# A change to a kernel

A Trainium2 kernel in Tile for eight cores. Each change is traced through the code before it is run; then its result is given, and at the end why.

## The inputs

From the reference program:

~~~python
kernel_name = 'mk_adj_preln_d1_adj_r2_39692c'
_drawn_inputs = setup_float32
def setup_float32(seed: int=0):
    np.random.seed(seed)
    _w = jnp.asarray
    def _rec_inputs():
        import jax
        import jax.numpy as jnp
        _gk = jax.random.key(0)
        x = -0.001547 + 1.001 * jax.random.normal(jax.random.fold_in(_gk, 1), (64, 128, 128), jnp.float32)
        _w = (1.0 + jnp.arange(128, dtype=jnp.float32)) ** (-0.5)
        _w = _w / _w.mean()
        _pij = jnp.clip(0.125 * _w[:, None] * _w[None, :], 0.0, 1.0)
        _a = jax.random.uniform(jax.random.fold_in(_gk, 2), (64, 128, 128)) < _pij
        _a = jnp.logical_or(_a, jnp.swapaxes(_a, -1, -2))
        _a = jnp.logical_or(_a, jnp.eye(128, dtype=bool))
        _af = _a.astype(jnp.float32)
        _af = _af * jax.random.uniform(jax.random.fold_in(_gk, 3), (64, 128, 128), jnp.float32, 0.05, 4.99997)
        adj = _af
        return (x, adj)
    x, adj = _rec_inputs()
    def _L0_gnn_setup():
        import jax, jax.numpy as jnp
        import numpy as np
        B, N, NAB, NF, NG = (8, 128, 128, 128, 64)
        CUTOFF = 5.0
        LN2 = float(np.log(2.0))
        def ssp(x):
            return jax.nn.softplus(x) - LN2
        key = jax.random.key(0)
        ks = jax.random.split(key, 12)
        r = jax.random.normal(ks[0], (B, N, NAB), dtype=jnp.float32)
        e = jax.random.uniform(ks[1], (B, N, N), dtype=jnp.float32) * CUTOFF
        A = (jax.random.uniform(ks[2], (B, N, N)) < 0.3).astype(jnp.float32)
        s = 0.05
        W1 = jax.random.normal(ks[3], (NF, NG), dtype=jnp.float32) * s
        b1 = jnp.zeros((NF,), jnp.float32)
        W2 = jax.random.normal(ks[4], (NF, NF), dtype=jnp.float32) * s
        b2 = jnp.zeros((NF,), jnp.float32)
        Wa = jax.random.normal(ks[5], (NF, NAB), dtype=jnp.float32) * s
        Wd1 = jax.random.normal(ks[6], (NAB, NF), dtype=jnp.float32) * s
        bd1 = jnp.zeros((NAB,), jnp.float32)
        Wd2 = jax.random.normal(ks[7], (NAB, NAB), dtype=jnp.float32) * s
        bd2 = jnp.zeros((NAB,), jnp.float32)
        return {'r': r, 'e': e, 'A': A, 'W1': W1, 'b1': b1, 'W2': W2, 'b2': b2, 'Wa': Wa, 'Wd1': Wd1, 'bd1': bd1, 'Wd2': Wd2, 'bd2': bd2}
    _L0_gnn_all = _L0_gnn_setup()
    _L0_gnn_in = {k: v for k, v in _L0_gnn_all.items() if k in ('W1', 'b1', 'W2', 'b2', 'Wa', 'Wd1', 'bd1', 'Wd2', 'bd2')}
    del _L0_gnn_all
    return {'x': x, 'adj': adj, 'L0_gnn_W1': _L0_gnn_in['W1'], 'L0_gnn_b1': _L0_gnn_in['b1'], 'L0_gnn_W2': _L0_gnn_in['W2'], 'L0_gnn_b2': _L0_gnn_in['b2'], 'L0_gnn_Wa': _L0_gnn_in['Wa'], 'L0_gnn_Wd1': _L0_gnn_in['Wd1'], 'L0_gnn_bd1': _L0_gnn_in['bd1'], 'L0_gnn_Wd2': _L0_gnn_in['Wd2'], 'L0_gnn_bd2': _L0_gnn_in['bd2']}
def setup_float32(seed=0):
    import zlib
    import numpy as np
    out = dict(_drawn_inputs(seed))
    spreads = {'L0_gnn_b1': (0.0, 0.1),
     'L0_gnn_b2': (0.0, 0.1),
     'L0_gnn_bd1': (0.0, 0.346),
     'L0_gnn_bd2': (0.0, 0.1)}
    factors = {}
    for name, (base, spread) in spreads.items():
        noise = np.random.default_rng([zlib.crc32(name.encode()), seed]).standard_normal(out[name].shape)
        drawn = base * np.exp(spread * noise) if base else spread * noise
        out[name] = jnp.asarray(drawn.astype(out[name].dtype))
    for name, factor in factors.items():
        out[name] = (out[name] * factor).astype(out[name].dtype)
    return out
def setup_inputs():
    return {k: jnp.asarray(v).astype(jnp.bfloat16) for k, v in setup_float32(0).items()}
~~~

## The kernel

This version passes the check below. Parts that the changes do not touch are left out, as marked.

~~~python
import contextlib
import math
import numpy as np
import ml_dtypes
from concourse import mybir
import concourse.bass as bass
AF = mybir.ActivationFunctionType
OP = mybir.AluOpType
BF = mybir.dt.bfloat16
F32 = mybir.dt.float32
I32 = mybir.dt.int32
ET = mybir.EngineType
NB = 8
LN2 = math.log(2.0)
WIDTH = 5.0 / 63.0
GSCALE = math.sqrt(0.5) / WIDTH
MAGIC = 8388608.0
CH = 7
NG = 5
NS = NG * CH
NV = NG * 128
TARGET = 105000
IF_EXTRA = 60000
ZS = (4, (1,))
PHASES = (17,)
ACT_SQ = ()
class Plan:
    LAT = {"T": 200, "A": 210, "V": 150, "G": 150, "D": 0}
    def __init__(self, rings, target):
        self.ops, self.wr, self.rings, self.target = [], {}, rings, target
        self.users, self.avail = {}, {}
    def arrive(self, tok, t):
        self.avail[tok] = t
    def op(self, engs, fn, rd=(), wr=(), ring=(), mode=None, after=(), extra=0):
        i = len(self.ops)
        deps = {}
        for t in rd:
            for w in self.wr.get(t, ()):
                deps[w] = True
            if t not in self.wr and t not in self.avail:
                raise KeyError(t)
            self.users.setdefault(t, []).append(i)
        for a in after:
            deps.setdefault(a, False)
        for t in wr:
            self.wr.setdefault(t, []).append(i)
            self.users.setdefault(t, []).append(i)
        base = max([self.avail.get(t, 0) for t in rd], default=0)
        for r, t, off in ring:
            if i not in self.users.setdefault(t, []):
                self.users[t].append(i)
        self.ops.append(dict(engs=engs, fn=fn, deps=deps, ring=ring, mode=mode, base=base, extra=extra, i=i))
        return i
    def run(self, ifop):
# ... lines 55 to 66 left out
        free = {"T": 0, "A": 0, "V": 0, "G": 0}
# ... lines 68 to 74 left out
        def dep_time(i, e):
            t = ops[i]["base"]
            for d, data in ops[i]["deps"].items():
                if not data:
                    t = max(t, start[d])
                elif eng[d] == e:
                    t = max(t, fin[d] + (0 if e == "T" else 110))
                else:
                    t = max(t, fin[d] + self.LAT[eng[d]])
            return t
# ... lines 85 to 100 left out
        while ready:
# ... lines 102 to 121 left out
            for c in cand:
                s, i, e, d = c
                if s + d > fast[i] and s + d > self.target - (tail[i] - min(ops[i]["engs"].values())):
                    continue
                keep.append(c)
            smin = min(keep)[0]
            e0 = min(keep)[2]
            pick = [c for c in keep if c[2] == e0 and c[0] <= smin + 120]
            s, i, e, d = max(pick, key=lambda c: (tail[c[1]], -c[0]))
            if i == ifop:
                for x in free:
# ... lines 133 to 147 left out
        assert len(order) == n
        order.sort(key=lambda i: (start[i], i))
        self.start, self.fin, self.eng = start, fin, eng
        return order
def input_shard_spec():
    return {
        "x": (("core_a", "core_b", "hbm"), None, None),
        "adj": (("core_a", "core_b", "hbm"), None, None),
    }
def kernel(tc, ins, outs):
# ... lines 158 to 172 left out
    fc_np = np.zeros((128, 8), np.float32)
    fc_np[:, 0:NG] = 16.0 * (7 - 128.0 * np.arange(NG)[None])
    fc_np[:, NG] = -GSCALE * WIDTH * (ar % 64)
    fc_d = nc.inline_tensor(fc_np, name="cst_f32")
    sel_np = np.zeros((128, 2 * CH, 64), np.float32)
    for k in range(2 * CH):
        sel_np[(k // CH) * 8 + k % CH, k, :] = 1.0
    sel_d = nc.inline_tensor(sel_np.reshape(128, 2 * CH * 64).astype(bf), name="cst_sel")
    PARTS = ((0,), (1, 2), (3, 4))
    NSB = 38
    P = Plan({"mm": 2, "z": 3, "y": 1, "key": 6, "gt": 10, "hs": 4, "o": 8, "zs": 2, "sq": 4, "sq2": 3, "ch": 1, "S": NSB, "r0": 2,
              "rT": 2}, TARGET)
    with (
        tc.sbuf_pool(name="const", bufs=1) as cp,
        tc.sbuf_pool(name="scat", bufs=NSB) as sp,
        tc.sbuf_pool(name="hbuf", bufs=3) as hp,
        tc.psum_pool(name="psA", bufs=2) as psA,
        tc.psum_pool(name="psZ", bufs=3) as psZ,
        tc.psum_pool(name="psY", bufs=1) as psY,
        tc.manual_schedule(engines={ET.PE, ET.Activation, ET.DVE, ET.Pool}),
    ):
        E = {"T": nc.tensor, "A": nc.scalar, "V": nc.vector, "G": nc.gpsimd}
        def copy(e, dst, src):
            (nc.scalar.copy if e == "A" else E[e].tensor_copy)(dst, src)
        warm = cp.tile([128, 1], BF, name="warm")
        nc.vector.memset(warm[:], 0.0)
        ones = cp.tile([128, 128], BF, name="ones")
        nc.vector.memset(ones[:], 1.0)
        adjN = [cp.tile([128, 4, 128], BF, name=f"adjN{gm}") for gm in range(2)]
        cst = cp.tile([128, 384], BF, name="cst")
        cst2 = cp.tile([128, 640], BF, name="cst2")
        fc = cp.tile([128, 8], F32, name="fc")
# ... lines 205 to 208 left out
        nc.scalar.dma_start(out=cst2[:], in_=cst_d[:, 384:1024])
        nc.scalar.activation(warm[:], warm[:], AF.Derivative_Erf)
        xN = cp.tile([128, NB, 128], BF, name="xN")
        nc.sync.dma_start(out=xN[:], in_=x.rearrange("b i j -> i b j"))
        wraw = cp.tile([128, 5, 128], BF, name="wraw")
# ... lines 214 to 217 left out
        sel = cp.tile([128, 2 * CH * 64], BF, name="sel")
        nc.sync.dma_start(out=sel[:], in_=sel_d[:, :])
        bcol = cp.tile([128, 2], BF, name="bcol")
        for n, k in enumerate(("b1", "bd1")):
            nc.sync.dma_start(out=bcol[:, n : n + 1], in_=ins["L0_gnn_" + k].rearrange("(p o) -> p o", o=1))
        brow = cp.tile([1, 2, 128], BF, name="brow")
        for n, k in enumerate(("b2", "bd2")):
            nc.sync.dma_start(out=brow[:, n, :], in_=ins["L0_gnn_" + k].rearrange("(o f) -> o f", o=1))
        xR = cp.tile([128, 2, 512], BF, name="xR")
# ... lines 227 to 239 left out
        goff = fc[:, 0:NG]
        offb = fc[:, NG : NG + 1]
        iota = cp.tile([128, NV], F32, name="iota")
        X = [cp.tile([128, 4, 256], BF, name=f"X{gm}") for gm in range(2)]
        Pm = [cp.tile([128, NV], BF, name=f"Pm{b}") for b in range(NB)]
        nz = [cp.tile([128, 4, 128], BF, name=f"nz{gm}") for gm in range(2)]
        nch, nm1, nsq, nmid, b16, tot, ovf, sd, vv = (
            cp.tile([128, NB], F32, name=k) for k in ("nch", "nm1", "nsq", "nmid", "b16", "tot", "ovf", "sd", "vv")
        )
        nchb = cp.tile([128, NB], BF, name="nchb")
        rel = cp.tile([128, NB, NG], BF, name="rel")
        novf = cp.tile([128, 1], F32, name="novf")
        keep = cp.tile([128, 1], F32, name="keep")
        novi = cp.tile([128, 1], I32, name="novi")
        st = cp.tile([128, NB, 6], F32, name="st")
        mv = cp.tile([128, NB, 2], F32, name="mv")
        kc = [[cp.tile([128, 4, len(p), 8], F32, name=f"kc{gm}_{n}") for n, p in enumerate(PARTS)] for gm in range(2)]
        Dm = [[cp.tile([128, 4, 128], BF, name=f"Dm{gm}_{g}") for g in range(NG)] for gm in range(2)]
        A2P = [[cp.tile([128, 4, 128], BF, name=f"A2P{gm}_{g}") for g in range(NG)] for gm in range(2)]
        eT = [[cp.tile([128, 4, 128], BF, name=f"eT{gm}_{n}") for n in range(len(PARTS))] for gm in range(2)]
        part_of = {g: (n, p.index(g)) for n, p in enumerate(PARTS) for g in p}
        bc = cp.tile([128, 2], F32, name="bc")
        wT = cp.tile([128, 5, 128], BF, name="wT")
        W1T, W2T, WaT, Wd1T, Wd2T = (wT[:, n, :] for n in range(5))
        brep = cp.tile([128, 2, 128], F32, name="brep")
        xb = cp.tile([128, 2, 4, 128], F32, name="xb")
        iot = xb[:].rearrange("p g k e -> p (g k e)")[:, 0:NV].bitcast(I32)
        rf, rfb, A2T = (
            [cp.tile([128, 4, 128], BF, name=f"{k}{gm}") for gm in range(2)] for k in ("rf", "rfb", "A2T")
        )
        rfP = [[cp.tile([128, 4, 128], BF, name=f"rfP{gm}_{g}") for g in range(NG)] for gm in range(2)]
        yden = cp.tile([128, 2, 512], BF, name="yden")
        every = [cp.tile([128, 8, 512], BF, name=f"every{gm}") for gm in range(2)]
        H = {}
        P.op({"G": 606}, lambda e: nc.gpsimd.iota(iot, pattern=[[1, NV]], base=0, channel_multiplier=0), wr=["iot"])
        P.op({"G": 656, "V": 400}, lambda e: E[e].tensor_copy(iota[:], iot), rd=["iot"], wr=["iota"])
        for gm in range(2):
            for n in range(len(PARTS)):
                P.op({"G": 455}, lambda e, gm=gm, n=n: nc.gpsimd.memset(eT[gm][n][:], 0.0), wr=[f"eT0{gm}{n}"])
        P.op({"G": 125}, lambda e: nc.gpsimd.tensor_copy(bc[:], bcol[:]), rd=["bcol"], wr=["bc"])
        P.op({"G": 881}, lambda e: nc.gpsimd.memset(yden[:], 0.0), wr=["yden"])
        def startup(gm):
            bs = slice(4 * gm, 4 * gm + 4)
            def t_nz(e):
                nc.vector.tensor_scalar(nz[gm][:], adjN[gm][:], 0.0, None, OP.not_equal)
            P.op({"V": 202}, t_nz, [f"adj{gm}"], [f"nz{gm}"])
            def t_dg(e):
                H["dg", gm] = psZ.tile([128, 4], F32, name="dg", tag="z")
                for b4 in range(4):
                    nc.tensor.matmul(
                        H["dg", gm][:, b4 : b4 + 1], nz[gm][:, b4, :], ones[:, 0:1], start=True, stop=True
                    )
            P.op({"T": 110}, t_dg, [f"nz{gm}"], [("dg", gm)], [("z", ("dg", gm), 0)])
            def t_nch(e):
                nc.vector.tensor_scalar(nch[:, bs], H["dg", gm][:], float(CH // 2), 1.0 / CH, OP.add, OP.mult)
                nc.vector.tensor_scalar(nch[:, bs], nch[:, bs], MAGIC, None, OP.add)
                nc.vector.tensor_scalar(nchb[:, bs], nch[:, bs], MAGIC, None, OP.subtract)
            P.op({"V": 470}, t_nch, [("dg", gm)], [f"nchb{gm}"])
            def t_dc(e):
                H["dc", gm] = psA.tile([128, 4, 128], F32, name="dc", tag="mm")
                for b4 in range(4):
                    nc.tensor.matmul(H["dc", gm][:, b4, :], nz[gm][:, b4, :], Upm, start=True, stop=True)
            P.op({"T": 430}, t_dc, [f"nz{gm}", "cst"], [("dc", gm)], [("mm", ("dc", gm), 0)])
            def t_aT(e):
                H["aT", gm] = psA.tile([128, 4, 128], BF, name="aT", tag="mm")
                for b4 in range(4):
                    nc.tensor.transpose(H["aT", gm][:, b4, :], adjN[gm][:, b4, :], ident)
            P.op({"T": 430}, t_aT, [f"adj{gm}", "cst"], [("aT", gm)], [("mm", ("aT", gm), 0)])
            def t_ch(e):
                H["ch", gm] = cp.tile([128, 4, 128], F32, name="ch")
                nc.scalar.activation(H["ch", gm][:], H["dc", gm][:], AF.Copy, bias=MAGIC + 52.0, scale=1.0 / CH)
            P.op({"A": 478}, t_ch, [("dc", gm)], [("ch", gm)], [("ch", ("ch", gm), 0)])
            def t_X0(e):
                copy(e, X[gm][:, :, 0:128], H["aT", gm][:])
            P.op({"A": 478, "V": 331}, t_X0, [("aT", gm)], [f"Xe{gm}"])
            def t_A2T(e):
                if e == "A":
                    nc.scalar.activation(A2T[gm][:], H["aT", gm][:], AF.Square)
                else:
                    E[e].tensor_tensor(A2T[gm][:], X[gm][:, :, 0:128], X[gm][:, :, 0:128], OP.mult)
            P.op({"V": 335, "G": 1107}, t_A2T, [f"Xe{gm}"], [f"A2T{gm}"])
            def t_bps(e):
                t = H["bps", gm] = psZ.tile([128, 2, 4], F32, name="bps", tag="z")
                nc.tensor.matmul(t[:, 0, :], Ust, nchb[:, bs], start=True, stop=True)
                nc.tensor.matmul(t[:, 1, :], ones[:], nchb[:, bs], start=True, stop=True)
            P.op({"T": 60}, t_bps, [f"nchb{gm}", "cst"], [("bps", gm)], [("z", ("bps", gm), 0)])
            def t_n1(e):
                nc.vector.tensor_scalar(nm1[:, bs], nchb[:, bs], -1.0, None, OP.add)
                nc.vector.tensor_tensor(nsq[:, bs], nchb[:, bs], nchb[:, bs], OP.mult)
            P.op({"V": 150}, t_n1, [f"nchb{gm}"], [f"nm1{gm}"])
            def t_mid(e):
                t = H["bps", gm]
                nc.vector.scalar_tensor_tensor(nmid[:, bs], t[:, 0, :], -2.0, nm1[:, bs], OP.mult, OP.subtract)
            P.op({"V": 75}, t_mid, [("bps", gm), f"nm1{gm}"], [f"nmid{gm}"])
            def t_b16(e):
                nc.vector.tensor_scalar(b16[:, bs], H["bps", gm][:, 0, :], 16.0, None, OP.mult)
                nc.vector.tensor_copy(tot[:, bs], H["bps", gm][:, 1, :])
            P.op({"V": 140}, t_b16, [("bps", gm)], [f"b16{gm}"])
            def t_rel(e):
                nc.vector.tensor_tensor(
                    rel[:, bs, :], b16[:, bs].unsqueeze(2).to_broadcast([128, 4, NG]),
                    goff.unsqueeze(1).to_broadcast([128, 4, NG]), OP.add,
                )
            P.op({"V": 85}, t_rel, [f"b16{gm}", "fc"], [f"rel{gm}"])
            def t_ord1(e):
                nc.vector.tensor_scalar(H["ch", gm][:], H["ch", gm][:], MAGIC, 9.0, OP.subtract, OP.mult)
            P.op({"V": 335}, t_ord1, [("ch", gm)], [("ch9", gm)])
            def t_ord2(e):
                nc.vector.tensor_tensor(X[gm][:, :, 128:256], H["ch", gm][:], H["dc", gm][:], OP.add)
            P.op({"V": 602}, t_ord2, [("ch9", gm), ("ch", gm), ("dc", gm)], [f"Xw{gm}"])
            for lo, hi, da, dv in ((0, 128, 293, 163), (128, NV, 613, 263)):
                for b in range(4 * gm, 4 * gm + 4):
                    def t_sq(e, b=b, lo=lo, hi=hi):
                        t = H["sq", b, lo] = cp.tile([128, hi - lo], BF, name=f"sq{min(lo, 1)}", bufs=3 if lo else 4)
                        nc.scalar.activation(t[:], iota[:, lo:hi], AF.Square, bias=nmid[:, b : b + 1], scale=2.0)
                    rg = "sq" if lo == 0 else "sq2"
                    P.op({"A": da}, t_sq, ["iota", f"nmid{gm}"], [("sq", b, lo)], [(rg, ("sq", b, lo), 0)])
                    def t_hot(e, b=b, lo=lo, hi=hi):
                        nc.vector.tensor_scalar(
                            Pm[b][:, lo:hi], H["sq", b, lo][:], nsq[:, b : b + 1], None, OP.is_lt
                        )
                    P.op({"V": dv}, t_hot, [("sq", b, lo), f"nm1{gm}"], [f"Pm{b}{lo}"])
        startup(0)
        startup(1)
        def t_ovf(e):
            nc.vector.tensor_scalar(ovf[:], tot[:], NV + 0.5, None, OP.is_gt, OP.add, accum_out=novf[:])
            nc.vector.tensor_scalar(keep[:], novf[:], 0.5, None, OP.is_lt)
            nc.vector.tensor_copy(novi[:], novf[:])
        P.op({"V": 460}, t_ovf, ["b160", "b161"], ["ovf"])
# ... lines 369 to 371 left out
        def t_seed(e):
            nc.vector.tensor_scalar(vv[:], mv[:, :, 1], 1e-5, None, OP.add)
            nc.vector.tensor_scalar(sd[:].bitcast(I32), vv[:].bitcast(I32), 1, None, OP.logical_shift_right)
            nc.vector.tensor_scalar(sd[:].bitcast(I32), sd[:].bitcast(I32), -1.0, float(0x5F3759DF), OP.mult, OP.add)
        P.op({"V": 470}, t_seed, [f"mv{b}" for b in range(NB)], ["sd_"])
        def t_newton(e):
            for _ in range(3):
                nt = cp.tile([128, NB], F32, name="nt")
                nc.gpsimd.tensor_tensor(nt[:], sd[:], sd[:], OP.mult)
                nc.gpsimd.tensor_tensor(nt[:], nt[:], vv[:], OP.mult)
                nc.gpsimd.tensor_scalar(nt[:], nt[:], -0.5, 1.5, OP.mult, OP.add)
                nc.gpsimd.tensor_tensor(sd[:], sd[:], nt[:], OP.mult)
        P.op({"G": 3100}, t_newton, ["sd_"], ["sd"])
        def t_w(e):
            H["wps"] = psZ.tile([128, 5, 128], BF, name="wps", tag="z")
            for n in range(5):
                nc.tensor.transpose(H["wps"][:, n, :], wraw[:, n, :], ident)
        P.op({"T": 330}, t_w, ["wraw", "cst"], ["wps"], [("z", "wps", 0)])
        def t_w1(e):
            nc.scalar.activation(wT[:, 0, :], H["wps"][:, 0, :], AF.Copy, scale=math.sqrt(math.pi) / 2.0)
        P.op({"A": 158}, t_w1, ["wps"], ["W1"])
        P.op({"A": 478, "V": 331}, lambda e: copy(e, wT[:, 1:5, :], H["wps"][:, 1:5, :]), ["wps"], ["W"])
        def t_bpp(e):
            bpp = H["bpp"] = psZ.tile([128, 2, 128], F32, name="bpp", tag="z")
            for n, wt in enumerate((W2T, Wd2T)):
                nc.tensor.matmul(bpp[:, n, :], nln2[0], wt, start=True, stop=False)
                nc.tensor.matmul(bpp[:, n, :], nln2[1], wt, start=False, stop=False)
                nc.tensor.matmul(bpp[:, n, :], ones[0:1, :], brow[0:1, n, :], start=False, stop=True)
        P.op({"T": 600}, t_bpp, ["W", "brow", "cst2"], ["bpp"], [("z", "bpp", 0)])
        P.op({"A": 264, "V": 331}, lambda e: copy(e, brep[:], H["bpp"][:]), ["bpp"], ["brep"])
        for gm in range(2):
            bs = slice(4 * gm, 4 * gm + 4)
            def t_norm(e, gm=gm):
                t = H["r0", gm] = cp.tile([128, 4, 128], BF, name="r0", bufs=2)
                for b4 in range(4):
                    b = 4 * gm + b4
                    nc.vector.tensor_scalar(
                        t[:, b4, :], xN[:, b, :], mv[:, b, 0:1], sd[:, b : b + 1], OP.subtract, OP.mult
                    )
            P.op({"V": 410}, t_norm, ["xN", "sd"] + [f"mv{b}" for b in range(NB)], [("r0", gm)], [("r0", ("r0", gm), 0)])
            def t_rT(e, gm=gm):
                t = H["ptx", gm] = psZ.tile([128, 4, 128], BF, name="ptx", tag="z")
                for b4 in range(4):
                    nc.tensor.transpose(t[:, b4, :], H["r0", gm][:, b4, :], ident)
            P.op({"T": 264}, t_rT, [("r0", gm)], [("ptx", gm)], [("z", ("ptx", gm), 0)])
            def t_relu(e, gm=gm):
                t = H["rT", gm] = cp.tile([128, 4, 128], BF, name="rT", bufs=2)
                if e == "A":
                    nc.scalar.activation(t[:], H["ptx", gm][:], AF.Relu)
                else:
                    nc.vector.tensor_scalar(t[:], H["ptx", gm][:], 0.0, None, OP.max)
            P.op({"A": 478, "V": 331}, t_relu, [("ptx", gm)], [("rT", gm)], [("rT", ("rT", gm), 0)])
            def t_prf(e, gm=gm):
                t = H["prf", gm] = psZ.tile([128, 4, 128], F32, name="prf", tag="z")
                for b4 in range(4):
                    nc.tensor.matmul(t[:, b4, :], H["rT", gm][:, b4, :], WaT, start=True, stop=True)
            P.op({"T": 264}, t_prf, [("rT", gm), "W"], [("prf", gm)], [("z", ("prf", gm), 0)])
            P.op({"A": 478, "V": 598}, lambda e, gm=gm: copy(e, rf[gm][:], H["prf", gm][:]), [("prf", gm)], [f"rf{gm}"])
            def t_rfb(e, gm=gm):
                E[e].tensor_tensor(
                    rfb[gm][:], rf[gm][:], brep[:, 0, :].unsqueeze(1).to_broadcast([128, 4, 128]), OP.mult
                )
            P.op({"V": 602, "G": 1107}, t_rfb, [f"rf{gm}", "brep"], [f"rfb{gm}"])
            def t_xb(e, gm=gm):
                E[e].tensor_tensor(
                    xb[:, gm], xR[:, gm].rearrange("p (k e) -> p k e", k=4),
                    brep[:, 1, :].unsqueeze(1).to_broadcast([128, 4, 128]), OP.add,
                )
            P.op({"V": 602, "G": 1107}, t_xb, ["xR", "brep"], [f"xb{gm}"])
        def dense(gm):
            yd = psY.tile([128, 4, 128], F32, name="yd", tag="y")
            pd = psA.tile([128, 2, 512], F32, name="pd", tag="mm")
            z = psZ.tile([128, 4, 128], F32, name="zd", tag="z")
            gd = cp.tile([128, 512], BF, name="gd")
            hd = cp.tile([128, 512], BF, name="hd")
            od = cp.tile([128, 4, 128], BF, name="od")
            with tc.For_i(0, 128) as pp:
                i = bass.ds(pp, 1)
                nc.tensor.matmul(
                    pd[:, 0, :], ident[:, i].to_broadcast([128, 128]), adjN[gm][:], start=True, stop=True
                )
                nc.scalar.activation(gd[:], pd[:, 0, :], AF.Derivative_Erf, bias=offb, scale=GSCALE)
                nc.tensor.matmul(pd[:, 1, :], W1T[0:64, :], gd[0:64, :], start=True, stop=True)
                nc.scalar.activation(hd[:], pd[:, 1, :], AF.Softplus, bias=bc[:, 0:1])
                for b4 in range(4):
                    nc.tensor.matmul(z[:, b4, :], hd[:, 128 * b4 : 128 * b4 + 128], W2T, start=True, stop=True)
                nc.vector.tensor_tensor(od[:], z[:], rf[gm][:], OP.mult)
                for b4 in range(4):
                    nc.tensor.matmul(yd[:, b4, i], od[:, b4, :], A2T[gm][:, b4, i], start=True, stop=True)
            for b4 in range(4):
                nc.tensor.matmul(z[:, b4, :], rfb[gm][:, b4, :], A2T[gm][:, b4, :], start=True, stop=True)
            yv = yden[:, gm, :].rearrange("p (b i) -> p b i", b=4)
            nc.vector.tensor_copy(yv, z[:])
            nc.vector.tensor_tensor(yv, yd[:], yv, OP.add)
        def t_if(e):
            flag = nc.values_load(novi[0:1, 0:1], min_val=0, max_val=NB)
            with tc.If(flag > 0):
                for gm in range(2):
                    dense(gm)
        def gather(gm, g):
            n, gi = part_of[g]
            lo = 0 if g == 0 else 128
            for bp in range(2):
                bs = slice(2 * bp, 2 * bp + 2)
                key, pg = ("key", gm, g, bp), ("pg", gm, g, bp)
                def views(t):
                    return t[:].rearrange("p b i -> p (b i)").bitcast(BF).rearrange("p (b i t) -> p b i t", b=2, t=2)
                def t_pg(e, bp=bp, pg=pg):
                    t = H[pg] = psZ.tile([128, 2, 2, 128], F32, name="pg", tag="z")
                    pm = [Pm[4 * gm + 2 * bp + bb][:, 128 * g : 128 * g + 128] for bb in range(2)]
                    for bb in range(2):
                        nc.tensor.matmul(
                            t[:, :, bb, :], pm[bb], X[gm][:, 2 * bp + bb, :].rearrange("p (k i) -> p k i", k=2),
                            start=bb == 0, stop=False,
                        )
                    for bb in range(2):
                        b = 4 * gm + 2 * bp + bb
                        nc.tensor.matmul(
                            t[:, 1, bb, :], pm[bb], rel[:, b, g : g + 1].to_broadcast([128, 128]),
                            start=False, stop=False,
                        )
                    nc.tensor.matmul(t[:, 1], rowl, rowr, start=False, stop=True)
                b0 = 4 * gm + 2 * bp
                P.op({"T": 600}, t_pg, [f"Xe{gm}", f"Xw{gm}", f"rel{gm}", "cst2", f"Pm{b0}{lo}", f"Pm{b0 + 1}{lo}"],
                     [pg], [("z", pg, 0)])
                def t_key(e, key=key, pg=pg):
                    t = H[key] = cp.tile([128, 2, 128], F32, name="key", bufs=6)
                    nc.vector.tensor_scalar(
                        t[:].bitcast(I32), H[pg][:, 1].bitcast(I32), -2147483648, None, OP.bitwise_or
                    )
                P.op({"V": 331}, t_key, [pg], [("k0", key)], [("key", key, 0)])
                def t_low(e, key=key, pg=pg):
                    copy(e, views(H[key])[:, :, :, 0], H[pg][:, 0])
                P.op({"A": 264}, t_low, [("k0", key), pg], [key])
                def t_sq(e, key=key, pg=pg, bs=bs):
                    kv = views(H[key])
                    if e == "A":
                        nc.scalar.activation(A2P[gm][g][:, bs, :], H[pg][:, 0], AF.Square)
                    else:
                        E[e].tensor_tensor(A2P[gm][g][:, bs, :], kv[:, :, :, 0], kv[:, :, :, 0], OP.mult)
                if (gm, g, bp) in ACT_SQ:
                    P.op({"A": 264}, t_sq, [pg], [f"A2P{gm}{g}"])
                else:
                    P.op({"V": 331, "G": 681}, t_sq, [key], [f"A2P{gm}{g}"])
                for bb in range(2):
                    def t_max(e, key=key, bp=bp, bb=bb):
                        nc.vector.max(kc[gm][n][:, 2 * bp + bb, gi, :], H[key][:, bb, :])
                    P.op({"V": 202}, t_max, [key], [f"kc{gm}{n}"])
                def t_dm(e, key=key, bs=bs):
                    copy(e, Dm[gm][g][:, bs, :], views(H[key])[:, :, :, 1])
                P.op({"V": 331, "G": 336, "A": 264}, t_dm, [key], [f"Dm{gm}{g}"])
        def etrans(gm, n):
            m = 8 * len(PARTS[n])
            def t_pt(e):
                t = H["pt", gm, n] = psZ.tile([m, 4, 128], BF, name="pt", tag="z")
                for b4 in range(4):
                    ev = kc[gm][n][:, b4].rearrange("p g s -> p (g s)").bitcast(BF)
                    nc.tensor.transpose(t[:, b4, :], ev.rearrange("p (s t) -> p s t", t=2)[:, :, 0], ident)
            P.op({"T": 264}, t_pt, [f"kc{gm}{n}"], [("pt", gm, n)], [("z", ("pt", gm, n), 0)])
            P.op({"A": 478, "V": 331}, lambda e: copy(e, eT[gm][n][0:m], H["pt", gm, n][:]),
                 [("pt", gm, n), f"eT0{gm}{n}"], [f"eT{gm}{n}"])
        def gather_rf(gm, g):
            lo = 0 if g == 0 else 128
            def t_pf(e):
                t = H["pf", gm, g] = psZ.tile([128, 4, 128], F32, name="pf", tag="z")
                for b4 in range(4):
                    nc.tensor.matmul(
                        t[:, b4, :], Pm[4 * gm + b4][:, 128 * g : 128 * g + 128], rf[gm][:, b4, :],
                        start=True, stop=True,
                    )
# ... lines 542 to 545 left out
        for gm in range(2):
# ... lines 547 to 552 left out
        def part_units(gm):
            u = []
            for n, p in enumerate(PARTS):
                u += [((gm, n, s), (gm, n, s + 1)) for s in range(0, len(p) * CH - 1, 2)]
            return u
# ... lines 558 to 560 left out
        NU = len(units)
        def slot_of(t):
            gm, n, s = t
            return gm, PARTS[n][s // CH], s % CH
        last = {}
        def chain(kind, i):
            a = [last[kind]] if kind in last else []
            last[kind] = i
            return a
        def unit_group(us, phase):
            key = ("gt", us[0])
            def t_pa(e):
                t = H["pa", us[0]] = psA.tile([128, 2, 512], F32, name="pa", tag="mm")
                for d, u in enumerate(us):
                    (ga, na, sa), (gb, nb, sb) = units[u]
                    if ga == gb:
                        nc.tensor.matmul(
                            t[:, d, :], sel[:, 64 * sa : 64 * sa + 128], eT[ga][na][:].rearrange("p b v -> p (b v)"),
                            start=True, stop=True,
                        )
                    else:
                        for h, (gg, nn, ss) in enumerate(units[u]):
                            nc.tensor.matmul(
                                t[64 * h : 64 * h + 64, d, :], sel[:, 64 * ss : 64 * ss + 64],
                                eT[gg][nn][:].rearrange("p b v -> p (b v)"), start=True, stop=True,
                                tile_position=(0, 64 * h),
                            )
            toks = sorted({f"eT{t[0]}{t[1]}" for u in us for t in units[u]})
            i = P.op({"T": 262 * len(us)}, t_pa, ["sel"] + toks, [("pa", us[0])], [("mm", ("pa", us[0]), 0)],
                     after=([last["pa"]] if "pa" in last else []) + phase)
            last["pa"] = i
            def t_g(e):
                t = H[key] = cp.tile([128, 2, 512], BF, name="gt", bufs=10)
                nc.scalar.activation(
                    t[:, 0 : len(us), :], H["pa", us[0]][:, 0 : len(us), :], AF.Derivative_Erf, bias=offb, scale=GSCALE
                )
            return P.op({"A": 144 + 427 * len(us)}, t_g, [("pa", us[0]), "fc"], [key], [("gt", key, 0)],
                        mode="erf", after=phase)
        def expand(us, phase):
            gk = ("gt", us[0])
            def t_ph(e):
                for u in us:
                    H["ph", u] = psA.tile([128, 2, 512], F32, name="ph", tag="mm")
                for d, u in enumerate(us):
                    for h in range(2):
                        sl = slice(64 * h, 64 * h + 64)
                        nc.tensor.matmul(H["ph", u][:, h, :], W1T[sl, :], H[gk][sl, d, :], start=True, stop=True)
            i = P.op({"T": 110 + 290 * len(us)}, t_ph, [gk, "W1"], [("ph", u) for u in us],
                     [("mm", ("ph", u), 350 * d) for d, u in enumerate(us)], after=([last["ph"]] if "ph" in last else []) + phase)
            last["ph"] = i
            res = []
            for u in us:
                def t_sp(e, u=u):
                    H["hs", u] = hp.tile([128, 2, 512], BF, name="hs", bufs=4)
                    nc.scalar.activation(H["hs", u][:], H["ph", u][:], AF.Softplus, bias=bc[:, 0:1])
                res.append(P.op({"A": 998}, t_sp, [("ph", u), "bc"], [("hs", u)], [("hs", ("hs", u), 0)], mode="sp",
                                after=phase))
            return res
        def slot(u, h):
            t = units[u][h]
            gm, g, s = slot_of(t)
            zt, ot = ("z", t), ("o", t)
            def t_eq(e):
                H["S", t] = sp.tile([128, 4, 128], BF, name="S")
                nc.vector.tensor_scalar(H["S", t][:], Dm[gm][g][:], -1.0 - s, None, OP.is_equal)
# ... lines 626 to 628 left out
            def t_mul(e):
                E[e].tensor_tensor(H["S", t][:], H["S", t][:], A2P[gm][g][:], OP.mult)
            P.op({"V": 335, "G": 1107}, t_mul, [("eq", t), f"A2P{gm}{g}"], [("S", t)])
            def t_z(e):
                H[zt] = psZ.tile([128, 4, 128], F32, name="z", tag="z")
                for b4 in range(4):
                    nc.tensor.matmul(
                        H[zt][:, b4, :], H["hs", u][:, h, 128 * b4 : 128 * b4 + 128], W2T, start=True, stop=True
                    )
            i = P.op({"T": 264}, t_z, [("hs", u), "W", f"rfP{gm}{g}"], [zt], [("z", zt, 0)], after=[last["z"]] if "z" in last else [])
            last["z"] = i
            oc = [last["o"]] if "o" in last else []
            if (2 * u + h) % ZS[0] in ZS[1]:
                def t_zs(e):
                    H["zs", t] = hp.tile([128, 4, 128], BF, name="zs", bufs=2)
                    nc.scalar.copy(H["zs", t][:], H[zt][:])
                P.op({"A": 478}, t_zs, [zt], [("zs", t)], [("zs", ("zs", t), 0)])
                def t_o(e):
                    H[ot] = hp.tile([128, 4, 128], BF, name="o", bufs=8)
                    nc.vector.tensor_tensor(H[ot][:], H["zs", t][:], rfP[gm][g][:], OP.mult)
                P.op({"V": 335}, t_o, [("zs", t), f"rfP{gm}{g}"], [ot], [("o", ot, 0)], after=oc)
            else:
                def t_o(e):
                    H[ot] = hp.tile([128, 4, 128], BF, name="o", bufs=8)
                    nc.vector.tensor_tensor(H[ot][:], H[zt][:], rfP[gm][g][:], OP.mult)
                P.op({"V": 602}, t_o, [zt, f"rfP{gm}{g}"], [ot], [("o", ot, 0)], after=oc)
            last["o"] = len(P.ops) - 1
            def t_y(e):
                if ("y", gm) not in H:
                    y = H["y", gm] = psY.tile([128, 4, 128], F32, name="yps", tag="y")
                    for b4 in range(4):
                        nc.tensor.matmul(y[:, b4, :], rfb[gm][:, b4, :], A2T[gm][:, b4, :], start=b4 == 0, stop=False)
                    H["cnt", gm] = 0
                H["cnt", gm] += 1
                for b4 in range(4):
                    nc.tensor.matmul(
                        H["y", gm][:, b4, :], H[ot][:, b4, :], H["S", t][:, b4, :],
                        start=False, stop=H["cnt", gm] == NS and b4 == 3,
                    )
            first = gm not in ycount
            ycount[gm] = ycount.get(gm, 0) + 1
            i = P.op({"T": 528 if first else 264}, t_y, [ot, ("S", t)] + ([f"rfb{gm}", f"A2T{gm}"] + [("ysb", 0)] * gm if first else []),
                     [("y", gm)], [("y", ("y", gm), 0)] if first else [],
                     after=[last[("y", gm)]] if ("y", gm) in last else [])
            last[("y", gm)] = i
        ycount = {}
        def finish(gm):
            def t_ysb(e):
                H["ysb", gm] = cp.tile([128, 4, 128], BF, name="ysb", bufs=2)
                nc.vector.scalar_tensor_tensor(
                    H["ysb", gm][:], H["y", gm][:], keep[:], yden[:, gm, :].rearrange("p (b i) -> p b i", b=4),
                    OP.mult, OP.add,
                )
            P.op({"V": 663}, t_ysb, [("y", gm), "IF"], [("ysb", gm)])
            def t_y1(e):
                H["y1", gm] = psZ.tile([128, 4, 128], F32, name="y1", tag="z")
                nc.tensor.matmul(H["y1", gm][:], Wd1T, H["ysb", gm][:], start=True, stop=True)
            P.op({"T": 262}, t_y1, [("ysb", gm)], [("y1", gm)], [("z", ("y1", gm), 0)])
            def t_s(e):
                H["s", gm] = cp.tile([128, 4, 128], BF, name="s", bufs=2)
                nc.scalar.activation(H["s", gm][:], H["y1", gm][:], AF.Softplus, bias=bc[:, 1:2])
            P.op({"A": 571}, t_s, [("y1", gm), "bc"], [("s", gm)], mode="sp", after=erfs[-1])
            def t_y2(e):
                y2 = H["y2", gm] = psZ.tile([128, 4, 128], F32, name="y2", tag="z")
                sv = H["s", gm][:].rearrange("p b (i k) -> p b i k", k=4)
                for k in range(4):
                    for b4 in range(4):
                        nc.tensor.matmul(
                            y2[32 * b4 : 32 * b4 + 32, k, :], sv[:, b4, :, k], Wd2T,
                            start=True, stop=True, tile_position=(0, 32 * b4),
                        )
            P.op({"T": 500}, t_y2, [("s", gm)], [("y2", gm)], [("z", ("y2", gm), 0)])
            def t_mine(e):
                H["mine", gm] = cp.tile([128, 4, 128], BF, name=f"mine{gm}")
                nc.vector.tensor_tensor(H["mine", gm][:], H["y2", gm][:], xb[:, gm], OP.add)
            P.op({"V": 602}, t_mine, [("y2", gm), f"xb{gm}"], [("mine", gm)])
            def t_send(e):
                with tc.collective(replica_groups=[list(range(8))], shared_outs=[every[gm][:]], sems=1) as cc:
                    (recv,) = cc.sems
                    cc.remote_dma_broadcast_einops(
                        every[gm][:], H["mine", gm][:].rearrange("p k e -> p (k e)"), remote_sem=recv,
                        repeat="R p f -> S p R f",
                    )
                    cc.wait_inc(recv, 16, acquire=[every[gm][:]])
                nc.sync.dma_start(
                    out=out.rearrange("(r g b) (i k) e -> g (b i) r (k e)", r=8, g=2, k=4)[gm], in_=every[gm][:]
                )
            P.op({"G": 1500}, t_send, [("mine", gm)], [("sent", gm)], extra=(18000, 9000)[gm])
        rds = ["ovf", "W", "W1", "bc", "fc", "yden", "adj0", "adj1"]
        rds += [f"{k}{gm}" for k in ("rf", "rfb", "A2T") for gm in range(2)]
        ifop = P.op({"T": 0}, t_if, rds, ["IF"], [("mm", "IFm", 0), ("z", "IFz", 0), ("y", "IFy", 0)], extra=IF_EXTRA)
        erfs, sps = [], []
        lo = 0
# ... lines 722 to 737 left out
~~~

## The check

Each version is built for the chip and then run in the instruction-level simulator with its race detector on. The run must end, and the outputs must be finite and agree with the reference within bounds. A version can fail by a data race, a semaphore race, a deadlock, NaN or inf, wrong values, a read of memory that it has not written, or a refusal by the build. The simulator fills memory that was never written with NaN and refuses most reads of bytes that still belong to an earlier tile. Tile gives a tile its slot at its first write; tiles of one tag take their slots in the order in which the code first writes them, while other ready work may be reordered; a deadlock over slots is found when the kernel is built. The race detector takes semaphore waits and drains, with what follows from them, as order. Queue order serves between TensorE's matmuls and transposes, except in the row-tile case below; on another engine it does not order a compute instruction's write after an earlier compute instruction's read, whatever the distance. It also counts as data races, when nothing orders them, two engines on one PSUM bank and 32-partition quadrant, reads included; two matmuls from different row tiles of one tiling mode into one bank and quadrant; and two Pool instructions in which different Q7 cores both read or both write the same 16 partitions, the cores being counted from each operand's start partition. A wait on an engine's compute instruction covers its earlier compute instructions. Most reads of SBUF or PSUM bytes last written under another tensor's name are refused, padding included.

## Change 1, to the kernel above

~~~diff
--- before.py
+++ after.py
@@ -23,6 +23,8 @@
 IF_EXTRA = 60000
 ZS = (4, (1,))
 PHASES = (17,)
+HSB = 10
+NSBUF = 38
 ACT_SQ = ()
 class Plan:
     LAT = {"T": 200, "A": 210, "V": 150, "G": 150, "D": 0}
@@ -179,9 +181,9 @@
         sel_np[(k // CH) * 8 + k % CH, k, :] = 1.0
     sel_d = nc.inline_tensor(sel_np.reshape(128, 2 * CH * 64).astype(bf), name="cst_sel")
     PARTS = ((0,), (1, 2), (3, 4))
-    NSB = 38
-    P = Plan({"mm": 2, "z": 3, "y": 1, "key": 6, "gt": 10, "hs": 4, "o": 8, "zs": 2, "sq": 4, "sq2": 3, "ch": 1, "S": NSB, "r0": 2,
-              "rT": 2}, TARGET)
+    NSB = NSBUF
+    P = Plan({"mm": 2, "z": 3, "y": 1, "key": 6, "gt": 10, "hs": HSB, "o": 6, "zs": 2, "sq": 4, "sq2": 3, "ch": 1, "S": NSB, "r0": 1,
+              "rT": 1}, TARGET)
     with (
         tc.sbuf_pool(name="const", bufs=1) as cp,
         tc.sbuf_pool(name="scat", bufs=NSB) as sp,
@@ -269,7 +271,10 @@
         )
         rfP = [[cp.tile([128, 4, 128], BF, name=f"rfP{gm}_{g}") for g in range(NG)] for gm in range(2)]
         yden = cp.tile([128, 2, 512], BF, name="yden")
-        every = [cp.tile([128, 8, 512], BF, name=f"every{gm}") for gm in range(2)]
+        every = [cp.tile([128, 8, 512], BF, name="every")] * 2
+        mine = [cp.tile([128, 4, 128], BF, name=f"mine{gm}") for gm in range(2)]
+        ysb = cp.tile([128, 4, 128], BF, name="ysb")
+        sfin = cp.tile([128, 4, 128], BF, name="sfin")
         H = {}
         P.op({"G": 606}, lambda e: nc.gpsimd.iota(iot, pattern=[[1, NV]], base=0, channel_multiplier=0), wr=["iot"])
         P.op({"G": 656, "V": 400}, lambda e: E[e].tensor_copy(iota[:], iot), rd=["iot"], wr=["iota"])
@@ -402,7 +407,7 @@
         for gm in range(2):
             bs = slice(4 * gm, 4 * gm + 4)
             def t_norm(e, gm=gm):
-                t = H["r0", gm] = cp.tile([128, 4, 128], BF, name="r0", bufs=2)
+                t = H["r0", gm] = cp.tile([128, 4, 128], BF, name="r0", bufs=1)
                 for b4 in range(4):
                     b = 4 * gm + b4
                     nc.vector.tensor_scalar(
@@ -415,7 +420,7 @@
                     nc.tensor.transpose(t[:, b4, :], H["r0", gm][:, b4, :], ident)
             P.op({"T": 264}, t_rT, [("r0", gm)], [("ptx", gm)], [("z", ("ptx", gm), 0)])
             def t_relu(e, gm=gm):
-                t = H["rT", gm] = cp.tile([128, 4, 128], BF, name="rT", bufs=2)
+                t = H["rT", gm] = cp.tile([128, 4, 128], BF, name="rT", bufs=1)
                 if e == "A":
                     nc.scalar.activation(t[:], H["ptx", gm][:], AF.Relu)
                 else:
@@ -438,21 +443,17 @@
                     brep[:, 1, :].unsqueeze(1).to_broadcast([128, 4, 128]), OP.add,
                 )
             P.op({"V": 602, "G": 1107}, t_xb, ["xR", "brep"], [f"xb{gm}"])
-        def dense(gm):
-            yd = psY.tile([128, 4, 128], F32, name="yd", tag="y")
-            pd = psA.tile([128, 2, 512], F32, name="pd", tag="mm")
-            z = psZ.tile([128, 4, 128], F32, name="zd", tag="z")
-            gd = cp.tile([128, 512], BF, name="gd")
-            hd = cp.tile([128, 512], BF, name="hd")
-            od = cp.tile([128, 4, 128], BF, name="od")
+        def dense(gm, yd, pd, z):
+            gd, hd = (mine[k][:].rearrange("p k e -> p (k e)") for k in range(2))
+            od = ysb
             with tc.For_i(0, 128) as pp:
                 i = bass.ds(pp, 1)
                 nc.tensor.matmul(
                     pd[:, 0, :], ident[:, i].to_broadcast([128, 128]), adjN[gm][:], start=True, stop=True
                 )
-                nc.scalar.activation(gd[:], pd[:, 0, :], AF.Derivative_Erf, bias=offb, scale=GSCALE)
+                nc.scalar.activation(gd, pd[:, 0, :], AF.Derivative_Erf, bias=offb, scale=GSCALE)
                 nc.tensor.matmul(pd[:, 1, :], W1T[0:64, :], gd[0:64, :], start=True, stop=True)
-                nc.scalar.activation(hd[:], pd[:, 1, :], AF.Softplus, bias=bc[:, 0:1])
+                nc.scalar.activation(hd, pd[:, 1, :], AF.Softplus, bias=bc[:, 0:1])
                 for b4 in range(4):
                     nc.tensor.matmul(z[:, b4, :], hd[:, 128 * b4 : 128 * b4 + 128], W2T, start=True, stop=True)
                 nc.vector.tensor_tensor(od[:], z[:], rf[gm][:], OP.mult)
@@ -466,8 +467,11 @@
         def t_if(e):
             flag = nc.values_load(novi[0:1, 0:1], min_val=0, max_val=NB)
             with tc.If(flag > 0):
+                yd = psY.tile([128, 4, 128], F32, name="yd", tag="y")
+                pd = psA.tile([128, 2, 512], F32, name="pd", tag="mm")
+                z = psZ.tile([128, 4, 128], F32, name="zd", tag="z")
                 for gm in range(2):
-                    dense(gm)
+                    dense(gm, yd, pd, z)
         def gather(gm, g):
             n, gi = part_of[g]
             lo = 0 if g == 0 else 128
@@ -611,7 +615,7 @@
             res = []
             for u in us:
                 def t_sp(e, u=u):
-                    H["hs", u] = hp.tile([128, 2, 512], BF, name="hs", bufs=4)
+                    H["hs", u] = hp.tile([128, 2, 512], BF, name="hs", bufs=HSB)
                     nc.scalar.activation(H["hs", u][:], H["ph", u][:], AF.Softplus, bias=bc[:, 0:1])
                 res.append(P.op({"A": 998}, t_sp, [("ph", u), "bc"], [("hs", u)], [("hs", ("hs", u), 0)], mode="sp",
                                 after=phase))
@@ -644,12 +648,12 @@
                     nc.scalar.copy(H["zs", t][:], H[zt][:])
                 P.op({"A": 478}, t_zs, [zt], [("zs", t)], [("zs", ("zs", t), 0)])
                 def t_o(e):
-                    H[ot] = hp.tile([128, 4, 128], BF, name="o", bufs=8)
+                    H[ot] = hp.tile([128, 4, 128], BF, name="o", bufs=6)
                     nc.vector.tensor_tensor(H[ot][:], H["zs", t][:], rfP[gm][g][:], OP.mult)
                 P.op({"V": 335}, t_o, [("zs", t), f"rfP{gm}{g}"], [ot], [("o", ot, 0)], after=oc)
             else:
                 def t_o(e):
-                    H[ot] = hp.tile([128, 4, 128], BF, name="o", bufs=8)
+                    H[ot] = hp.tile([128, 4, 128], BF, name="o", bufs=6)
                     nc.vector.tensor_tensor(H[ot][:], H[zt][:], rfP[gm][g][:], OP.mult)
                 P.op({"V": 602}, t_o, [zt, f"rfP{gm}{g}"], [ot], [("o", ot, 0)], after=oc)
             last["o"] = len(P.ops) - 1
@@ -674,23 +678,21 @@
         ycount = {}
         def finish(gm):
             def t_ysb(e):
-                H["ysb", gm] = cp.tile([128, 4, 128], BF, name="ysb", bufs=2)
                 nc.vector.scalar_tensor_tensor(
-                    H["ysb", gm][:], H["y", gm][:], keep[:], yden[:, gm, :].rearrange("p (b i) -> p b i", b=4),
+                    ysb[:], H["y", gm][:], keep[:], yden[:, gm, :].rearrange("p (b i) -> p b i", b=4),
                     OP.mult, OP.add,
                 )
             P.op({"V": 663}, t_ysb, [("y", gm), "IF"], [("ysb", gm)])
             def t_y1(e):
                 H["y1", gm] = psZ.tile([128, 4, 128], F32, name="y1", tag="z")
-                nc.tensor.matmul(H["y1", gm][:], Wd1T, H["ysb", gm][:], start=True, stop=True)
+                nc.tensor.matmul(H["y1", gm][:], Wd1T, ysb[:], start=True, stop=True)
             P.op({"T": 262}, t_y1, [("ysb", gm)], [("y1", gm)], [("z", ("y1", gm), 0)])
             def t_s(e):
-                H["s", gm] = cp.tile([128, 4, 128], BF, name="s", bufs=2)
-                nc.scalar.activation(H["s", gm][:], H["y1", gm][:], AF.Softplus, bias=bc[:, 1:2])
+                nc.scalar.activation(sfin[:], H["y1", gm][:], AF.Softplus, bias=bc[:, 1:2])
             P.op({"A": 571}, t_s, [("y1", gm), "bc"], [("s", gm)], mode="sp", after=erfs[-1])
             def t_y2(e):
                 y2 = H["y2", gm] = psZ.tile([128, 4, 128], F32, name="y2", tag="z")
-                sv = H["s", gm][:].rearrange("p b (i k) -> p b i k", k=4)
+                sv = sfin[:].rearrange("p b (i k) -> p b i k", k=4)
                 for k in range(4):
                     for b4 in range(4):
                         nc.tensor.matmul(
@@ -699,14 +701,13 @@
                         )
             P.op({"T": 500}, t_y2, [("s", gm)], [("y2", gm)], [("z", ("y2", gm), 0)])
             def t_mine(e):
-                H["mine", gm] = cp.tile([128, 4, 128], BF, name=f"mine{gm}")
-                nc.vector.tensor_tensor(H["mine", gm][:], H["y2", gm][:], xb[:, gm], OP.add)
+                nc.vector.tensor_tensor(mine[gm][:], H["y2", gm][:], xb[:, gm], OP.add)
             P.op({"V": 602}, t_mine, [("y2", gm), f"xb{gm}"], [("mine", gm)])
             def t_send(e):
                 with tc.collective(replica_groups=[list(range(8))], shared_outs=[every[gm][:]], sems=1) as cc:
                     (recv,) = cc.sems
                     cc.remote_dma_broadcast_einops(
-                        every[gm][:], H["mine", gm][:].rearrange("p k e -> p (k e)"), remote_sem=recv,
+                        every[gm][:], mine[gm][:].rearrange("p k e -> p (k e)"), remote_sem=recv,
                         repeat="R p f -> S p R f",
                     )
                     cc.wait_inc(recv, 16, acquire=[every[gm][:]])
~~~

### Trace

1. The hunks, in order.
 - Constants: `HSB = 10`, `NSBUF = 38`.
 - Plan rings: `NSB` stays 38; "hs" 4 to 10, "o" 8 to 6, "r0" and "rT" 2 to 1.
 - `every` becomes one [128, 8, 512] BF tile listed twice; `mine`, `ysb` and `sfin` become tiles made up front.
 - `t_norm`, `t_relu`: bufs 2 to 1.
 - `dense`: takes `yd, pd, z` as arguments; `gd, hd` are flat views of `mine[0]`, `mine[1]`; `od = ysb`.
 - `t_if`: makes the three PSUM tiles once.
 - `t_sp`: bufs=HSB. Both `t_o` forms: bufs=6.
 - `finish`: uses `ysb`, `sfin`, `mine[gm]`; `t_send` uses `mine[gm]`.

2. Space, per partition. An "hs" tile is 2 x 512 x 2 = 2048 bytes, so six more cost +12288. Two fewer "o" save 2048; one fewer "r0" and "rT" save 2048; one fewer `every` (8 x 512 x 2) saves 8192; the removed `gd`, `hd`, `od` save 3072; `ysb` and `s` at one buffer each save 2048; `mine0` and `mine1` existed already. The sum is 12288 - 17408 = -5120. SBUF use falls by 5 KiB, and the PSUM pools are unchanged.

3. Ring counts against pool counts: hs 10 with `bufs=HSB`, o 6 with `bufs=6` in both branches, r0 1 and rT 1 with `bufs=1`, S 38 with `bufs=NSB`. The planner therefore models the slots that Tile will hand out, and no tag has a stale count.

4. `r0` and `rT` with one buffer. Trip gm=0: `t_norm` writes r0, `t_rT` transposes it into ptx (z), `t_relu` writes rT, `t_prf` reads it. Trip gm=1: `t_norm` must follow `t_rT` of gm 0, and `t_relu` must follow `t_prf` of gm 0. Can z slots lock this? At worst ptx1 holds one of three z slots while prf0 wants one; ptx0 is freed by relu0, which needs only its own ptx. Other early holders (wps, bpp and pg among them) are freed by VectorE or ScalarE operations that need neither prf0 nor rT. No cycle is found among these operations.

5. "o" at six. Slot results are chained through `after=oc`, and y operations are chained per gm. Trips: the first six o tiles fill the ring, the seventh waits for the first y; a middle one likewise; in gm 1, o tiles may wait for y(1), which waits for `("ysb", 0)`. A leftover slot of part 0 (7 slots make three pairs and one single) may mix the two halves in one unit, and then one o slot may stay held by gm 1, with five left for gm 0 and progress still possible. The first y(0) must follow the IF, since IF needs the single y slot and `t_ysb` needs "IF". Before it, six o and three z slots could be filled by gm 0 while IF wants a z slot. Is that reached? IF carries `IF_EXTRA` of 60000 in its tail, which ranks it and its feeders (prf1, rfb1) far above slot work. The slot-granting lines of `run` and the unit ordering are left out, so this remains a residual risk rather than a shown fault.

6. `hs` at ten. `t_sp` writes H["hs", u] under one tag, and two `t_z` operations read each. More buffers let Softplus run further ahead; the W2T matmuls keep their chain. Each tile has its own slot until both readers finish.

7. `dense` shapes. `mine[k][:].rearrange("p k e -> p (k e)")` is [128, 512] BF, as `gd` and `hd` were; `gd[0:64, :]` and `hd[:, 128*b4 : ...]` slice an AP. `od = ysb` is [128, 4, 128] BF, so `od[:]` and `od[:, b4, :]` hold. The generator yields exactly two views. The activations now take `gd` and `hd` without `[:]`, as suits APs.

8. Sharing `yd, pd, z` over both dense calls. The end of dense(0) is `tensor_copy(yv, z)` and `tensor_tensor(yv, yd[:], yv)`; dense(1) then writes pd, z and yd by matmul. Does anything order TensorE's write after VectorE's read? They are accesses to one tile, so Tile's tracking supplies the wait, and it serializes same-bank pairs across engines. The Trainium skill's PSUM page says colliding engines on one bank and quadrant raise an error; these waits cover that. Every matmul there uses `start=True, stop=True`, so cleared has_written bits lose no partial sum.

9. Scratch reuse. `mine` and `ysb` may first be written inside the If. Later `t_ysb` reads "IF" and writes all of `ysb`; `t_mine` comes after that chain and writes all of `mine[gm]`. If the branch is skipped, these are the first writes and the reads follow them. The tensor name is the same throughout, so no foreign bytes are read.

10. `ysb` and `sfin` shared by the halves, with no Plan ring. Tile follows emission order, so the question is whether `t_ysb(1)` can be emitted before `t_y1(0)`. Emission is sorted by planned start. `t_y1(0)` is ready once ysb(0) ends and a z slot is free; `t_ysb(1)` needs all of y(1), whose first operation itself needs `("ysb", 0)` and whose chain is 35 x 264, over 9000 ns. The tail of y1(0) carries 18000 extra for the send, about 22000 in all, against about 14000 for the last y(1), so the picker prefers it. For `sfin`, s(1) needs y1(1) and hence the whole y(1) chain; s(0) waits for y1(0) and the starts of `erfs[-1]`, which also precede the final Softplus work. y2(0) follows s(0) by one 500 ns operation when a z slot frees. Emission order is 0 before 1, and the write-after-read is then a tracked wait between engines.

11. `every` shared by two collectives. Send(0): peers write `every`, `wait_inc(recv, 16)`, then the sync DMA reads `every` into `out`. Send(1): peers write the same 8192 bytes. Could a fast peer overwrite before the local DMA has read? A local wait alone would not bind a peer. The second collective names `shared_outs=[every[gm][:]]`, and a collective raises ready signals for which its peers wait. Its declared write of `every` depends on the DMA's read, so readiness follows the DMA's full completion. All cores run send(0) then send(1); the sync DMA waits on nothing from send(1), so no cycle across cores appears.

12. Broadcast sources: `mine[0]` and `mine[1]` remain separate tiles and each is written once after the If, so send(0) still reading `mine[0]` does not meet `t_mine(1)`. The writes into `every` stay [128, 8, 512].

13. Weighing: no certain fault follows from the printed lines. Remaining risks are a planner stall from the smaller o, r0 and rT rings in unseen lines, and the remote rewrite of `every`. The riskiest new access is that rewrite, closed by `shared_outs=[every[gm][:]]` with its ready signal behind the output DMA. The forecast is a pass.

Verdict before the run: it passes the check (chance of passing: 77 in 100).

### Result

The version passed the check.

## Why change 1 passed

A near version deadlocked:

~~~text
concourse.bass_interp.DeadlockException: Deadlock detected!
Tile pd_509 (needed by I-507, BassTileConditionalBlock from kernel.py::472) is waiting for a slot of tag 'mm' of pool 'psA' (bufs=2); only 1 of that tag's slots is held (by dc_291), but this control-flow block can't start until as many are free as its body uses.
If the tiles on a line above must be live at the same time, raise bufs= for their tag or give some of them another tag.
Core 0, ins I-577, InstTensorScalarPtr from kernel.py::503 deadlocked waiting for instruction I-507, BassTileConditionalBlock from kernel.py::472 to start in instruction I-577
[cut]
~~~

From that version to this one:

~~~diff
--- before.py
+++ after.py
@@ -444,8 +444,5 @@
                 )
             P.op({"V": 602, "G": 1107}, t_xb, ["xR", "brep"], [f"xb{gm}"])
-        def dense(gm):
-            yd = psY.tile([128, 4, 128], F32, name="yd", tag="y")
-            pd = psA.tile([128, 2, 512], F32, name="pd", tag="mm")
-            z = psZ.tile([128, 4, 128], F32, name="zd", tag="z")
+        def dense(gm, yd, pd, z):
             gd, hd = (mine[k][:].rearrange("p k e -> p (k e)") for k in range(2))
             od = ysb
@@ -471,6 +468,9 @@
             flag = nc.values_load(novi[0:1, 0:1], min_val=0, max_val=NB)
             with tc.If(flag > 0):
+                yd = psY.tile([128, 4, 128], F32, name="yd", tag="y")
+                pd = psA.tile([128, 2, 512], F32, name="pd", tag="mm")
+                z = psZ.tile([128, 4, 128], F32, name="zd", tag="z")
                 for gm in range(2):
-                    dense(gm)
+                    dense(gm, yd, pd, z)
         def gather(gm, g):
             n, gi = part_of[g]
~~~

The riskiest place is the start of the If block. The Plan reserves one slot per PSUM tag for it: `[("mm", "IFm", 0), ("z", "IFz", 0), ("y", "IFy", 0)]`. In this version `t_if` makes one `yd`, one `pd` and one `z`, and both `dense` calls share them, so the body's demand on "mm" equals the one slot planned.

The near version made `pd` inside each `dense` call, two tiles under a tag with bufs=2. Its message gives the rule: the block cannot start until as many slots are free as its body uses. One was held by `dc_291`, so one was free, and the block needed more than that. I-577, the `t_key` `tensor_scalar`, waited for the block. Likely `t_ord2`, which reads `dc` last and also runs on VectorE, stood behind it too, so `dc` was never released.

The kernel before the change also made `pd` per call and passed. Its rings differed, so likely its planned order started the block when no `dc` held an "mm" slot; `run` is partly left out.

Reusing the tiles is sound: Tile orders accesses to one tile between engines, queue order serves between TensorE's own, and every matmul in `dense` has `start=True, stop=True`.

On a chip. No chip run of this version is shown, and a pass in the simulator leaves that open.

The trace in hindsight. One number is false: step 10 puts the chain of y(1) at 35 x 264, but its first operation is planned at 528, so the chain is 34 x 264 + 528 = 9504; its "over 9000 ns" still holds. No step reached the deciding place. Step 8 asked only whether sharing `yd, pd, z` keeps reads and writes in order, not how many slots the If body takes against the Plan's "IFm". Step 3 compared ring sizes with pool sizes and left the body's use uncounted. Step 5 came nearest, with the block's wait for a z slot, but not "mm", the tag that failed in the near version.

The recount of step 2 agrees: 12288 - 17408 = -5120 bytes. Steps 5 and 10 rest on left-out lines of `run`; step 11 rests partly on how ready signals follow the output DMA. The pass settles the doubts of steps 5 and 11 for the simulator's check.

To carry over. When tiles are made inside a Tile If block under a hand-written slot plan, count how many slots of each tag the body takes and compare that with what the plan reserves, since the block starts only when they are free together.
